# A change to a kernel

A Trainium2 kernel in raw Bass. Each change is traced through the code before it is run; then its result is given, and at the end why.

## The inputs

The reference program's inputs, by name, type and shape:

~~~text
x: float32 [16, 64, 256]
ctx_2048: float32 [16, 64, 256]
L0_xattn_w_in: float32 [192, 64]
L0_xattn_b_in: float32 [192]
L0_xattn_w_out: float32 [64, 64]
L0_xattn_b_out: float32 [64]
L0_xattn_w_ct: float32 [64, 64]
L0_xattn_b_ct: float32 [64]
L0_ffn_gate_w: float32 [8, 256]
L0_ffn_w1: float32 [8, 128, 256]
L0_ffn_w2: float32 [8, 256, 128]
L0_ffn_w3: float32 [8, 128, 256]
L0_ffn_ws1: float32 [128, 256]
L0_ffn_ws2: float32 [256, 128]
L0_ffn_ws3: float32 [128, 256]
~~~

## The kernel

This version passes the check below. Parts that the changes do not touch are left out, as marked.

~~~python
from contextlib import ExitStack
import concourse.bass as bass
from concourse import mybir
F32 = mybir.dt.float32
BF16 = mybir.dt.bfloat16
U32 = mybir.dt.uint32
ALU = mybir.AluOpType
ACT = mybir.ActivationFunctionType
P = 128
B, C, T = 16, 64, 256
PAIRS = B * C // P
HALVES = 4 * PAIRS
H, D = 8, 8
HG = 4
BAND = 64
W = P + BAND
NE, INTER = 8, 128
PARTS = 3
SPAN = PARTS * D
MROW = 96
EPS = 1e-5
NEG = -3.0e38
SLOTS = 5
LOADS = 3
TURNS = 2 * PARTS - 1
LOOP_LO, LOOP_HI = 2, PAIRS - 2
def experts_of(s):
    return [NE] if s == 0 else [2 * s - 2, 2 * s - 1]
class Link:
    def __init__(self, eng, sem):
        self.eng, self.sem, self.base, self.n = eng, sem, 0, 0
    def __call__(self, ins):
        self.n += 1
        ins.then_inc(self.sem, 1)
        return self.n
    def wait(self, n=None, wait_ge=None):
        (wait_ge or type(self.eng).wait_ge)(self.eng, self.sem, self.base + (n or self.n))
    def enter(self, i, per):
        self.start, self.per = self.base + self.n, per
        self.base, self.n = (i - LOOP_LO) * per + self.start, 0
    def leave(self):
        assert self.n == self.per, f"{self.n} links in an iteration"
        self.base, self.n = self.start + (LOOP_HI - LOOP_LO) * self.per, 0
HELD = {mybir.EngineType.SP: "sync", mybir.EngineType.Pool: "pool", mybir.EngineType.DVE: "vector", mybir.EngineType.PE: "tensor",
        mybir.EngineType.Activation: "scalar"}
def build(nc, x, ctx_in, w_qkT, b_qk, w_vT, b_v, w_oT, b_o, w_ct, b_ct, gate_wT, w1T, w3T, w2T, ws1T, ws3T, ws2T, out):
    with ExitStack() as st:
        def sb(name, shape, dt=F32):
            return st.enter_context(nc.sbuf_tensor(name, shape, dt))
        def ps(name, shape):
            return st.enter_context(nc.psum_tensor(name, shape, F32))
        def sem(name):
            return st.enter_context(nc.semaphore(name))
# ... lines 54 to 59 left out
        q_dram = nc.dram_tensor("q_parts", (2, PARTS, D * H, T), BF16, kind="Internal").ap()
        k_dram = nc.dram_tensor("k_parts", (2, TURNS, D * H, T), BF16, kind="Internal").ap()
        wqk = sb("wqk", [P, 2, P])
        bqk = sb("bqk", [P, 2])
        wv = sb("wv", [P, P])
        bv = sb("bv", [P, 2, P])
        wo = sb("wo", [P, 2, C])
        wct = sb("wct", [P, P])
        bct = sb("bct", [P, 1])
        gw = sb("gw", [P, 2, NE])
        w1 = sb("w1", [P, 2, (NE + 1) * INTER])
        w3 = sb("w3", [P, 2, (NE + 1) * INTER])
        w2 = sb("w2", [P, NE + 1, T])
# ... lines 73 to 83 left out
        qs = sb("qs", [P, 4, HG, T], BF16)
        ks = sb("ks", [P, 4, HG, T], BF16)
# ... lines 86 to 114 left out
        NAMES = """x_in ctx_in w_qk_in w_v_in w_o_in w_ct_in w_gate_in w_ffn_in parts_out row_in crow_in out_done
# ... lines 116 to 121 left out
        S = {n: sem(n) for n in NAMES}
        loaded = [sem(f"loaded{j}") for j in range(4)]
        def hold(eng, sem, value):
            eng.wait_ge(sem, value).then_inc(S["held_" + HELD[eng.engine]], 1)
        def wait(eng, s, r, value, alone=False):
            i, low = r
            if value(low) > 0:
                (hold if alone or eng.engine == mybir.EngineType.SP else type(eng).wait_ge)(eng, S[s] if isinstance(s, str) else s, value(i))
        def run(eng, body, link=None, per=0):
            for i in range(-1, LOOP_LO):
                body((i, i))
            with eng.Fori(LOOP_LO, LOOP_HI) as i:
                if link:
                    link.enter(i, per)
                body((i, LOOP_LO))
                if link:
                    link.leave()
            for i in range(LOOP_HI, PAIRS + 2):
                body((i, i))
        def has_half(k):
            return 0 <= k < HALVES
        def has_pair(p):
            return 0 <= p < PAIRS
        block = st.enter_context(nc.Block())
        @block.sync
        def _(sp):
            sp.dma_start(xin[:, :], x[0:P, :]).then_inc(S["x_in"], 16)
            sp.wait_ge(S["zeros_ready"], 2)
            for b in range(2):
                c = slice(C * b, C * b + C)
                for t in range(2):
                    sp.dma_start(wqk[c, t, c], w_qkT[:, C * t:C * t + C]).then_inc(S["w_qk_in"], 16)
                    sp.dma_start(bqk[c, t:t + 1], b_qk[C * t:C * t + C, :]).then_inc(S["w_qk_in"], 16)
            for b in range(2):
                c = slice(C * b, C * b + C)
                sp.dma_start(wv[c, c], w_vT).then_inc(S["w_v_in"], 16)
                for kt in range(2):
                    sp.dma_start(bv[:, kt, c], b_v.to_broadcast([P, C])).then_inc(S["w_v_in"], 16)
            def stacks(i, low, off):
                slot = off % 4
                b, hh = slot // 2, slot % 2
                pair = (i + off // 4, low + off // 4)
                wait(sp, "st_done", (i, low), lambda i: 4 * (4 * i + off - 4 + 1))
                wait(sp, "parts_out", pair, lambda p: 16 * 4 * (p + 1))
                if pair[1] == 0:
                    sp.wait_ge(S["zeros_ready"], 6)
                    sp.wait_ge(S["ks_ready"], 1)
                for dst, src, turn in ((qs, q_dram, 0), (ks, k_dram, D)):
                    v0 = src[b].rearrange("a (d h) t -> (a d) (h t)", h=H)[0:SPAN, HG * hh * T:HG * (hh + 1) * T]
                    three = bass.AP(tensor=v0.tensor, offset=v0.offset, ap=[[turn * H * T, PARTS], [H * T, SPAN], [1, HG * T]])
                    sp.dma_start(dst[0:PARTS * SPAN, slot, :, :].rearrange("r h t -> r (h t)"), three).then_inc(loaded[slot], 16)
                sp.dma_start(qs[MROW:MROW + PARTS, slot, :, :], zrows[:, :].rearrange("a (h t) -> a h t", h=HG)).then_inc(loaded[slot], 16)
            def body(r):
                i, low = r
                for j in range(4):
# ... lines 177 to 182 left out
                    if has_half(klow + 1):
                        off = j + 1
                        slot, par = off % 4, off % 2
                        wait(sp, "mt_ready", r, lambda i: 4 * i + off + 1)
                        dst = qs[MROW:MROW + PARTS, slot, :, :].rearrange("a h (q t) -> a (h q) t", q=2)
                        sp.dma_start(dst, mt[:, par, :]).then_inc(S["row_in"], 16)
                    if j == 1 and has_half(klow + 3):
                        stacks(i, low, j + 3)
                    if j == 2 and has_pair(low):
                        wait(sp, "x2_ready", r, lambda i: i)
                        sp.dma_start(ctx[:, :], ctx_in[bass.ds(i * P, P), :]).then_inc(S["ctx_in"], 16)
                        sp.dma_start(xres[:, :], x[bass.ds(i * P, P), :]).then_inc(S["ctx_in"], 16)
                    if j == 0 and has_pair(low + 1):
                        wait(sp, "parts_ready", r, lambda i: i + 2)
                        wait(sp, "dup_ready", r, lambda i: i + 2)
                        wait(sp, loaded[3], r, lambda i: 16 * LOADS * (i + 1))
                        for b in range(2):
                            for t, (dram, n) in enumerate(((q_dram, PARTS), (k_dram, TURNS))):
                                sp.dma_start(dram[b].rearrange("a r t -> r a t"),
                                             parts[C * b:C * b + C, t, 0:n, :]).then_inc(S["parts_out"], 16)
# ... lines 203 to 205 left out
                    if j == 3 and has_pair(low - 1):
                        wait(sp, "combt_ready", r, lambda i: i)
                        wait(sp, "cb_ready", r, lambda i: i - 1)
                        sp.dma_start(crow[:, :].rearrange("a (e t) -> a e t", e=NE), combT[:, :]).then_inc(S["crow_in"], 16)
            run(sp, body)
            sp.wait_ge(S["out_done"], 16 * PAIRS)
        @block.scalar
        def _(act):
            act.wait_ge(S["zeros_ready"], 4)
            for h in range(H):
                act.dma_start(wo[32 * (h % HG):32 * (h % HG) + D, h // HG, :], w_oT[D * h:D * h + D, :]).then_inc(S["w_o_in"], 16)
            act.dma_start(wo[D:D + 1, 0, :], b_o).then_inc(S["w_o_in"], 16)
            for b in range(2):
                c = slice(C * b, C * b + C)
                act.dma_start(wct[c, c], w_ct).then_inc(S["w_ct_in"], 16)
                act.dma_start(bct[c, :], b_ct).then_inc(S["w_ct_in"], 16)
            act.dma_start(gw[:, :, :], gate_wT.rearrange("(c p) e -> p c e", p=P)).then_inc(S["w_gate_in"], 16)
            for w_sb, big, shared in ((w1, w1T, ws1T), (w3, w3T, ws3T)):
                act.dma_start(w_sb[:, :, 0:NE * INTER], big.rearrange("(c p) e -> p c e", p=P)).then_inc(S["w_ffn_in"], 16)
                act.dma_start(w_sb[:, :, NE * INTER:], shared.rearrange("(c p) e -> p c e", p=P)).then_inc(S["w_ffn_in"], 16)
            act.dma_start(w2[:, 0:NE, :], w2T).then_inc(S["w_ffn_in"], 16)
            act.dma_start(w2[:, NE, :], ws2T).then_inc(S["w_ffn_in"], 16)
            def exp(r, j, n):
                i, low = r
                kt, g0 = n // 2, 2 * (n % 2)
                wait(act, "st_done", r, lambda i: 4 * (4 * i + j) + n + 1)
                if n == 0:
                    wait(act, "pv_done", r, lambda i: 4 * i + j - 1)
                act.activation(pt[:, j % 2, kt, g0:g0 + 2, :], st_ps[:, n % 2, 0:2 * W].rearrange("p (h w) -> p h w", h=2),
                               ACT.Exp, scale=float(D) ** -0.5).then_inc(S["exp_done"], 1)
            def max_rows(r, j):
                wait(act, "mt_done", r, lambda i: 4 * i + j + 2)
                if has_half(4 * r[1] + j):
                    wait(act, "st_done", r, lambda i: 4 * (4 * i + j) + 1)
                wait(act, "row_in", r, lambda i: 16 * (4 * i + j))
                act.copy(mt[:, (j + 1) % 2, :], st_ps[0:PARTS * 2 * HG, 0, 2 * W:]).then_inc(S["mt_ready"], 1)
            def tanh(r, o, s):
                n = len(experts_of(s)) * P
                wait(act, "up_done", r, lambda i: SLOTS * (i + o) + s + 1)
                wait(act, "hidden_ready", r, lambda i: SLOTS * (i + o) + s)
                act.activation(th[:, 0:n], h_ps[:, 0:n], ACT.Tanh, scale=0.5).then_inc(S["tanh_done"], 1)
            def body(r):
                i, low = r
                mid, tail, new = has_pair(low - 1), has_pair(low - 2), has_pair(low + 1)
                for j in range(4):
# ... lines 251 to 258 left out
                    if j == 0 and new:
                        wait(act, "qk_done", r, lambda i: i + 2)
                        wait(act, "parts_out", r, lambda i: 16 * 4 * (i + 1))
                        for t in range(2):
                            act.activation(parts[:, t, 0, :], m_ps[:, T * t:T * t + T], ACT.Identity,
                                           bias=bqk[:, t:t + 1]).then_inc(S["part1_ready"], 1)
                    if here:
                        exp(r, j, 1)
# ... lines 267 to 286 left out
                    if j == 2 and mid:
                        wait(act, "gt_done", r, lambda i: i)
                        act.copy(gT[:, :], m_ps[0:NE, 0:P]).then_inc(S["gt_ready"], 1)
                        tanh(r, -1, 0)
                    if j == 3 and mid:
                        tanh(r, -1, 2)
                        wait(act, "combt_done", r, lambda i: i)
                        wait(act, "crow_in", r, lambda i: 16 * (i - 1))
                        act.copy(combT[:, :], m_ps[0:NE, 0:P]).then_inc(S["combt_ready"], 1)
                    if here:
                        exp(r, j, 3)
# ... lines 298 to 301 left out
            run(act, body)
        @block.gpsimd
        def _(pool):
            link = Link(pool, S["pool_link"])
            link(pool.memset(mhalf[:, :], -0.5))
            link.wait()
            def constants():
                link(pool.memset(ks[:, :, :, :].rearrange("p a b c -> p (a b c)").bitcast(U32), 0))
                link(pool.memset(ident[:, :], 0.0))
                link(pool.memset(identb[:, :], 0.0))
                link(pool.memset(band[:, :, :], 0.0))
                link.wait()
                pool.memset(ks[MROW:MROW + PARTS, :, :, :], -1.0).then_inc(S["ks_ready"], 1)
                pool.wait_ge(S["ks_ready"], 1)
                for sign in (1, -1):
                    for t in range(2):
                        link(pool.affine_select(out=band[:, t, :], in_=band[:, t, :], compare_op=ALU.is_ge, fill=NEG,
                                                base=BAND + sign * (BAND - P) * t, pattern=[[sign, W]],
                                                channel_multiplier=-sign))
                    link.wait()
                for t in (ident, identb):
                    pool.affine_select(out=t[:, :], in_=t[:, :], compare_op=ALU.not_equal, fill=1.0, base=0,
                                       pattern=[[-1, P]], channel_multiplier=1).then_inc(S["ident_ready"], 1)
            def normalize(r, p, n, src, ve, nm, rs, dst, used):
                wait(pool, f"ve{n}_ready", r, lambda i: i + p + 1)
                pool.tensor_tensor(rs[:, :], ve[:, :], mhalf[:, :], ALU.pow).then_inc(S[f"rs{n}_ready"], 1)
                wait(pool, used, r, lambda i: i + p)
                wait(pool, f"rs{n}_ready", r, lambda i: i + p + 1, alone=True)
                pool.tensor_scalar(dst[:, :], src[:, :], nm[:, 0:1], rs[:, 0:1], ALU.add,
                                   ALU.mult).then_inc(S["xn_ready" if n == 1 else "xn2_ready"], 1)
            def band_cut(r, j, kt):
                wait(pool, "exp_done", r, lambda i: 4 * (4 * i + j) + 2 * kt + 2, alone=True)
                edge = BAND * (1 + kt)
                low_side = pt[:, j % 2, kt, :, 0:edge]
                high_side = pt[:, j % 2, kt, :, edge:W]
                pool.affine_select(out=low_side, in_=low_side, compare_op=ALU.is_ge, fill=0.0,
                                   base=BAND - BAND * kt, pattern=[[0, HG], [1, edge]],
                                   channel_multiplier=-1).then_inc(S["band_done"], 1)
                pool.affine_select(out=high_side, in_=high_side, compare_op=ALU.is_ge, fill=0.0,
                                   base=BAND + BAND * kt - edge, pattern=[[0, HG], [-1, W - edge]],
                                   channel_multiplier=1).then_inc(S["band_done"], 1)
            def spread(r, o):
                wait(pool, "gated_ready", r, lambda i: 4 * (i + o))
                wait(pool, "crow_in", r, lambda i: 16 * (i + o + 1), alone=True)
                pool.partition_broadcast(cb[:, :], crow[:, :], P).then_inc(S["cb_ready"], 1)
            def weigh(r, o, s):
                e0 = experts_of(s)[0]
                if s == 1:
                    wait(pool, "cb_ready", r, lambda i: i + o + 1)
                wait(pool, "hidden_ready", r, lambda i: SLOTS * (i + o) + s + 1)
                wait(pool, "down_done", r, lambda i: SLOTS * (i + o) + s - 1)
                pool.tensor_tensor(gwt[:, s % 2, :, :].rearrange("p e t -> p (e t)"), g[:, s % 2, :],
                                   cb[:, e0 * P:(e0 + 2) * P], ALU.mult).then_inc(S["gated_ready"], 1)
            def body(r):
                i, low = r
                mid, tail = has_pair(low - 1), has_pair(low - 2)
                for j in range(4):
                    here = has_half(4 * low + j)
                    if j == 0 and low == -1:
                        normalize(r, 1, 1, xin, ve1, nm1, rs1, xn, "v_done")
                        constants()
                    if j == 0 and tail:
                        weigh(r, -2, 1)
                    if j == 1 and tail:
                        weigh(r, -2, 3)
                    if here:
                        band_cut(r, j, 0)
                    if j == 0 and has_pair(low + 1):
                        wait(pool, "parts_out", r, lambda i: 16 * 4 * (i + 1))
                        wait(pool, "part2_ready", r, lambda i: i + 2)
                        pool.tensor_tensor(parts[:, :, 2, :], rest[:, :, :], parts[:, :, 1, :],
                                           ALU.subtract).then_inc(S["parts_ready"], 1)
                    if j == 0 and tail:
                        weigh(r, -2, 2)
                    if j == 1 and mid:
                        normalize(r, -1, 2, x2, ve2, nm2, rs2, xn2, "xt_done")
                    if j == 1 and tail:
                        weigh(r, -2, 4)
                    if j == 3 and has_pair(low + 2):
# ... lines 381 to 383 left out
                    if j == 3 and mid:
                        spread(r, -1)
            run(pool, body)
        @block.vector
        def _(dve):
            link = Link(dve, S["dve_link"])
            dve.memset(wqk[:, :, :], 0.0).then_inc(S["zeros_ready"], 1)
            dve.memset(wv[:, :], 0.0).then_inc(S["zeros_ready"], 1)
            dve.memset(wo[:, :, :], 0.0).then_inc(S["zeros_ready"], 1)
            dve.memset(wct[:, :], 0.0).then_inc(S["zeros_ready"], 1)
            dve.memset(zrows[:, :].bitcast(U32), 0).then_inc(S["zeros_ready"], 1)
            def norm_stats(src, stat, mv, ve, nm, ready):
                link(dve.bn_stats(stat[:, :], src[:, :]))
                link.wait(wait_ge=hold)
                link(dve.bn_aggr(mv[:, :], stat[:, :]))
                link.wait()
                dve.tensor_scalar(nm[:, :], mv[:, 0:1], -1.0, None, ALU.mult)
                dve.tensor_scalar(ve[:, :], mv[:, 1:2], EPS, None, ALU.add).then_inc(S[ready], 1)
            def row_max(r, j, n):
                qt = n // 2
                wait(dve, "s_done", r, lambda i: 4 * (4 * i + j + 2) + n + 1, alone=True)
                for hd in range(2):
                    col = 2 * (2 * (n % 2) + hd) + qt
                    ins = dve.tensor_tensor_reduce(masked[:, 2 * n + hd, :], s_ps[:, n % 2, W * hd:W * hd + W], band[:, qt, :], 1.0, NEG,
                                                   ALU.add, ALU.max, mx[:, j % 2, col:col + 1])
                ins.then_inc(S["max_done"], 1)
            def max_head(r, j):
                wait(dve, "mt_done", r, lambda i: 4 * i + j + 1)
                wait(dve, "max_done", r, lambda i: 4 * (4 * i + j + 3))
                dve.tensor_copy(mparts[:, j % 2, 0, :], mx[:, j % 2, :]).then_inc(S["head_ready"], 1)
            def max_part(r, j, step):
                q = j % 2
                if step == 0:
                    wait(dve, "mparts_ready", r, lambda i: 4 * i + j + 2)
                    wait(dve, "head_ready", r, lambda i: 4 * i + j + 3)
                    dve.tensor_tensor(mrest[:, :], mx[:, q, :], mparts[:, q, 0, :], ALU.subtract).then_inc(S["mrest_ready"], 1)
                if step == 1:
                    wait(dve, "mrest_ready", r, lambda i: 4 * i + j + 3)
                    dve.tensor_copy(mparts[:, q, 1, :], mrest[:, :]).then_inc(S["mid_ready"], 1)
                if step == 2:
                    wait(dve, "mid_ready", r, lambda i: 4 * i + j + 3)
                    dve.tensor_tensor(mparts[:, q, 2, :], mrest[:, :], mparts[:, q, 1, :], ALU.subtract).then_inc(S["mparts_ready"], 1)
            def divide_turn(r, b, p):
                wait(dve, "pv_done", r, lambda i: 4 * (i + p) + 2 * b + 2)
                dve.transpose(o1[:, :, :].rearrange("p a b -> p (a b)"), pv_ps[:, :]).then_inc(S["pv_read"], 1)
            def divide_recip(r, b, p):
                wait(dve, "pv_read", r, lambda i: 2 * (i + p) + b + 1)
                link(dve.reciprocal(rden[:, :], o1[:, :, D]))
            def divide(r, b, p):
                link(dve.tensor_tensor(o2[:, :, 0:D], o1[:, :, 0:D], rden[:, :].unsqueeze(2).to_broadcast([P, 16, D]), ALU.mult))
            def divide_back(r, b, p):
                wait(dve, "o_done", r, lambda i: i + p)
                dve.transpose(oT[:, b, :], o2[:, :, :].rearrange("p a b -> p (a b)")).then_inc(S["oT_ready"], 1)
            def hidden(r, o, s):
                n = len(experts_of(s)) * P
                wait(dve, "tanh_done", r, lambda i: SLOTS * (i + o) + s + 1)
                link(dve.scalar_tensor_tensor(out=u[:, 0:n], in0=th[:, 0:n], scalar=1.0, in1=h_ps[:, 0:n],
                                              op0=ALU.add, op1=ALU.mult))
                link.wait()
                if s == 0:
                    wait(dve, "down_done", r, lambda i: SLOTS * (i + o))
                    dst = gwt[:, 0, 0, :]
                else:
                    wait(dve, "gated_ready", r, lambda i: 4 * (i + o) + max(s - 2, 0))
                    dst = g[:, s % 2, 0:n]
                dve.scalar_tensor_tensor(out=dst, in0=u[:, 0:n], scalar=0.5, in1=h_ps[:, 2 * P:2 * P + n],
                                         op0=ALU.mult, op1=ALU.mult).then_inc(S["hidden_ready"], 1)
            def first_rest(r):
                wait(dve, "part1_ready", r, lambda i: 2 * (i + 2))
                wait(dve, "parts_ready", r, lambda i: i + 1)
                for t in range(2):
                    ins = dve.scalar_tensor_tensor(out=rest[:, t, :], in0=m_ps[:, T * t:T * t + T],
                                                   scalar=bqk[:, t:t + 1], in1=parts[:, t, 0, :],
                                                   op0=ALU.add, op1=ALU.subtract)
                ins.then_inc(S["rest_ready"], 1)
            def part_copies(r):
                wait(dve, "part2_ready", r, lambda i: i + 2)
                wait(dve, "parts_out", r, lambda i: 16 * 4 * (i + 1))
                dve.tensor_copy(parts[:, 1, PARTS:TURNS, :], parts[:, 1, 0:TURNS - PARTS, :]).then_inc(S["dup_ready"], 1)
            def next_v(r):
                if r[1] == -1:
                    dve.wait_ge(S["w_v_in"], 16 * 6)
                wait(dve, "v_done", r, lambda i: i + 2)
                wait(dve, "v_ready", r, lambda i: i + 1)
                dve.tensor_tensor(vnext[:, :, :].rearrange("p a d -> p (a d)"), m_ps[:, 0:2 * P],
                                  bv[:, :, :].rearrange("p a d -> p (a d)"), ALU.add).then_inc(S["vnext_ready"], 1)
            def gate(r):
                wait(dve, "ctx_in", r, lambda i: 32 * i)
                wait(dve, "ct_done", r, lambda i: i - 1)
                wait(dve, "o_done", r, lambda i: i)
                dve.scalar_tensor_tensor(out=y[:, :], in0=m_ps[:, 0:T], scalar=0.0, in1=ctx[:, :],
                                         op0=ALU.max, op1=ALU.mult).then_inc(S["y_ready"], 1)
            def residual(r):
                if r[1] == 1:
                    dve.wait_ge(S["w_ct_in"], 16 * 4)
                wait(dve, "x2k_ready", r, lambda i: i - 1)
                wait(dve, "xn2_ready", r, lambda i: i - 1)
                wait(dve, "ct_done", r, lambda i: i)
                dve.scalar_tensor_tensor(out=x2[:, :], in0=m_ps[:, 0:T], scalar=bct[:, 0:1], in1=xres[:, :],
                                         op0=ALU.add, op1=ALU.add).then_inc(S["x2_ready"], 1)
                wait(dve, "x2_ready", r, lambda i: i)
                norm_stats(x2, stat2, mv2, ve2, nm2, "ve2_ready")
            def result(r):
                wait(dve, "x2k_ready", r, lambda i: i - 1)
                wait(dve, "out_done", r, lambda i: 16 * (i - 2))
                wait(dve, "down_done", r, lambda i: SLOTS * (i - 1))
                dve.tensor_tensor(res[:, :], y_ps[:, 0:T], x2k[:, :], ALU.add).then_inc(S["res_ready"], 1)
            def body(r):
                i, low = r
                mid, tail, new = has_pair(low - 1), has_pair(low - 2), has_pair(low + 1)
                for j in range(4):
                    ahead = has_half(4 * low + j + 2)
                    b, p = {0: (1, -1), 3: (0, 0)}.get(j, (0, -99))
                    ends = has_pair(low + p)
                    if ahead:
                        row_max(r, j, 0)
                    if j == 0 and low == -1:
                        dve.wait_ge(S["x_in"], 16)
                        norm_stats(xin, stat1, mv1, ve1, nm1, "ve1_ready")
                        dve.memset(qs[:, :, :, :].rearrange("p a b c -> p (a b c)").bitcast(U32), 0).then_inc(S["zeros_ready"], 1)
                        dve.memset(v[:, :, :, :, :], 1.0).then_inc(S["consts_ready"], 1)
                        dve.memset(o2[:, :, :], 1.0).then_inc(S["consts_ready"], 1)
                        for e in range(NE):
                            dve.memset(iota8[:, e:e + 1], float(e)).then_inc(S["consts_ready"], 1)
                        dve.wait_ge(S["consts_ready"], 2 + NE)
                        dve.wait_ge(S["ident_ready"], 2)
                        dve.wait_ge(S["w_qk_in"], 16 * 8)
                    if j == 0 and ahead:
                        row_max(r, j, 1)
                    if j == 0 and new:
                        first_rest(r)
                    if j == 3 and mid:
                        wait(dve, "gexp_ready", r, lambda i: i)
# ... lines 517 to 576 left out
                    if j == 0 and new:
                        part_copies(r)
                    if ahead:
                        max_part(r, j, 2)
                    if j == 0 and tail:
                        hidden(r, -2, 3)
                    if j == 0 and new:
                        next_v(r)
                    if j == 1 and tail:
                        hidden(r, -2, 4)
                    if j == 2 and mid:
                        hidden(r, -1, 0)
                        wait(dve, "g_done", r, lambda i: i, alone=True)
                        link(dve.max(gtop[:, :], m_ps[:, 0:NE]))
                        link.wait()
                        dve.tensor_scalar(gdif[:, :], m_ps[:, 0:NE], gtop[:, 0:1], None,
                                          ALU.subtract).then_inc(S["gdif_ready"], 1)
                    if j == 3 and mid:
# ... lines 595 to 597 left out
        def _(pe):
            def scores(r, j, n):
                slot, qt, g0 = (j + 2) % 4, n // 2, 2 * (n % 2)
                if n == 0:
                    wait(pe, loaded[slot], r, lambda i: 16 * LOADS * (i + (j + 2) // 4 + 1))
                wait(pe, "max_done", r, lambda i: 4 * (4 * i + j + 2) + n - 1)
                for hd in range(2):
                    ins = pe.matmul(s_ps[:, n % 2, W * hd:W * hd + W], qs[:, slot, g0 + hd, P * qt:P * qt + P],
                                    ks[:, slot, g0 + hd, BAND * qt:BAND * qt + W], start=True, stop=True)
                ins.then_inc(S["s_done"], 1)
            def scores_t(r, j, n):
# ... lines 609 to 614 left out
                for hd in range(2):
                    ins = pe.matmul(st_ps[:, n % 2, W * hd:W * hd + W], ks[:, j, g0 + hd, P * kt:P * kt + P],
                                    qs[:, j, g0 + hd, BAND * kt:BAND * kt + W], start=True, stop=True)
                ins.then_inc(S["st_done"], 1)
            def turn_max(r, j):
                wait(pe, "exp_done", r, lambda i: 4 * (4 * i + j) - 1)
                wait(pe, "mt_ready", r, lambda i: 4 * i + j + 1)
                wait(pe, "mparts_ready", r, lambda i: 4 * i + j + 2)
                pe.matmul(st_ps[0:PARTS * 2 * HG, 0, 2 * W:], mparts[:, (j + 1) % 2, :, :].rearrange("p a b -> p (a b)"), identb[:, :],
                          start=True, stop=True).then_inc(S["mt_done"], 1)
            def probs_v(r, j, kt):
                slot = (j - 1) % 4
                b, hh = slot // 2, slot % 2
                wait(pe, "band_done", r, lambda i: 4 * (4 * i + j - 1) + 2 * kt + 2)
                if kt == 0:
                    wait(pe, "v_ready", r, lambda i: i + (j + 3) // 4)
                    if hh == 0:
                        wait(pe, "pv_read", r, lambda i: (4 * i + j - 1) // 2 if isinstance(i, int) else 2 * i + (j - 1) // 2)
                for gq in range(HG):
                    ins = pe.matmul(pv_ps[32 * gq:32 * gq + 32, T * hh + BAND * kt:T * hh + BAND * kt + W],
                                    v[:, kt, b, HG * hh + gq, :], pt[:, (j - 1) % 2, kt, gq, :],
                                    start=(kt == 0), stop=(kt == 1), skip_group_check=True)
                if kt == 1:
                    ins.then_inc(S["pv_done"], 1)
            def up(r, o, s):
                es = experts_of(s)
                wait(pe, "hidden_ready", r, lambda i: SLOTS * (i + o) + s)
                if s == 0:
                    wait(pe, "xt_ready", r, lambda i: i + o + 1)
                    if r[1] + o == 0:
                        pe.wait_ge(S["w_ffn_in"], 16 * 6)
                for t, w in enumerate((w1, w3)):
                    for n, e in enumerate(es):
                        c0 = (2 * t + n) * P
                        for c in range(2):
                            ins = pe.matmul(h_ps[:, c0:c0 + P], w[:, c, e * INTER:(e + 1) * INTER], xn2T[:, c, :],
                                            start=(c == 0), stop=(c == 1))
                ins.then_inc(S["up_done"], 1)
            def down(r, o, s):
# ... lines 654 to 659 left out
                for n, e in enumerate(es):
                    ins = pe.matmul(y_ps[:, 0:T], gwt[:, s % 2, n, :], w2[:, e, :],
                                    start=(s == 0), stop=(s == SLOTS - 1 and n == 1))
                ins.then_inc(S["down_done"], 1)
            def qk(r):
                wait(pe, "combt_ready", r, lambda i: i - 1)
                if r[1] == -1:
                    pe.wait_ge(S["w_qk_in"], 16 * 8)
                wait(pe, "xn_ready", r, lambda i: i + 2)
                for t in range(2):
                    ins = pe.matmul(m_ps[:, T * t:T * t + T], wqk[:, t, :], xn[:, :], start=True, stop=True)
                ins.then_inc(S["qk_done"], 1)
            def project_v(r):
                wait(pe, "part1_ready", r, lambda i: 2 * (i + 2))
                wait(pe, "rest_ready", r, lambda i: i + 2)
                if r[1] == -1:
                    pe.wait_ge(S["w_v_in"], 16 * 6)
                for kt in range(2):
                    ins = pe.matmul(m_ps[:, P * kt:P * kt + P], xn[:, P * kt:P * kt + P], wv[:, :], start=True, stop=True)
                ins.then_inc(S["v_done"], 1)
            def project_o(r):
                wait(pe, "vnext_ready", r, lambda i: min(i + 2, PAIRS) if isinstance(i, int) else i + 2)
                if r[1] == 1:
                    pe.wait_ge(S["w_o_in"], 16 * 9)
                wait(pe, "oT_ready", r, lambda i: 2 * i)
                for b in range(2):
                    for hh in range(2):
                        ins = pe.matmul(m_ps[C * b:C * b + C, 0:T], wo[:, hh, :], oT[:, b, T * hh:T * hh + T],
                                        start=(hh == 0), stop=(hh == 1))
                ins.then_inc(S["o_done"], 1)
            def project_ct(r):
                if r[1] == 1:
                    pe.wait_ge(S["w_ct_in"], 16 * 4)
                wait(pe, "y_ready", r, lambda i: i)
                pe.matmul(m_ps[:, 0:T], wct[:, :], y[:, :], start=True, stop=True).then_inc(S["ct_done"], 1)
            def turn_x(r):
                wait(pe, "x2_ready", r, lambda i: i)
                wait(pe, "xn2_ready", r, lambda i: i)
                for c in range(2):
                    ins = pe.transpose(m_ps[:, P * c:P * c + P], xn2[:, P * c:P * c + P], ident[:, :])
                ins.then_inc(S["xt_done"], 1)
            def logits(r):
                if r[1] == 1:
                    pe.wait_ge(S["w_gate_in"], 16)
                wait(pe, "xt_ready", r, lambda i: i)
                for c in range(2):
                    ins = pe.matmul(m_ps[0:NE, 0:P], gw[:, c, :], xn2T[:, c, :], start=(c == 0), stop=(c == 1))
                ins.then_inc(S["gt_done"], 1)
            def turn_logits(r):
                wait(pe, "gt_ready", r, lambda i: i, alone=True)
                pe.transpose(m_ps[:, 0:NE], gT[:, :], ident[0:NE, 0:NE]).then_inc(S["g_done"], 1)
            def turn_comb(r):
                wait(pe, "gdif_ready", r, lambda i: i)
                wait(pe, "comb_ready", r, lambda i: i)
                pe.transpose(m_ps[0:NE, 0:P], comb[:, :], ident[:, :]).then_inc(S["combt_done"], 1)
            def body(r):
                i, low = r
# ... lines 717 to 719 left out
                    def s(n):
                        if ahead:
                            scores(r, j, n)
                    def t(n):
                        if here:
                            scores_t(r, j, n)
                    def pv(*kts):
                        if back:
                            for kt in kts:
                                probs_v(r, j, kt)
# ... lines 730 to 791 left out
                        t(2)
                        s(3)
                        if mid:
                            up(r, -1, 2)
                            turn_comb(r)
                        t(3)
            pe.wait_ge(S["ident_ready"], 2)
            run(pe, body)
DVE_LINKS = 21
_IN = ["x", "ctx_in", "w_qkT", "b_qk", "w_vT", "b_v", "w_oT", "b_o", "w_ct", "b_ct", "gate_wT", "w1T", "w3T", "w2T",
       "ws1T", "ws3T", "ws2T"]
def kernel(x, ctx_2048, L0_xattn_w_in, L0_xattn_b_in, L0_xattn_w_out, L0_xattn_b_out, L0_xattn_w_ct, L0_xattn_b_ct,
           L0_ffn_gate_w, L0_ffn_w1, L0_ffn_w2, L0_ffn_w3, L0_ffn_ws1, L0_ffn_ws2, L0_ffn_ws3):
    import numpy as np
    import concourse.bacc as bacc
    from concourse.bass_utils import run_bass_kernel_spmd
    a = {k: np.asarray(t) for k, t in locals().items() if k not in ("np", "bacc", "run_bass_kernel_spmd")}
    w_in, b_in = a["L0_xattn_w_in"], a["L0_xattn_b_in"]
    w_qk = w_in[:2 * C].reshape(2, H, D, C).transpose(3, 0, 2, 1).reshape(C, 2 * C)
    b_qk = b_in[:2 * C].reshape(2, H, D).transpose(0, 2, 1).reshape(2 * C, 1)
    ins = {
        "x": a["x"].reshape(B * C, T), "ctx_in": a["ctx_2048"].reshape(B * C, T),
        "w_qkT": w_qk, "b_qk": b_qk,
        "w_vT": w_in[2 * C:].T, "b_v": b_in[2 * C:].reshape(1, C),
        "w_oT": a["L0_xattn_w_out"].T, "b_o": a["L0_xattn_b_out"].reshape(1, C),
        "w_ct": a["L0_xattn_w_ct"], "b_ct": a["L0_xattn_b_ct"].reshape(C, 1),
        "gate_wT": a["L0_ffn_gate_w"].T,
        "w1T": a["L0_ffn_w1"].transpose(2, 0, 1).reshape(T, NE * INTER),
        "w3T": a["L0_ffn_w3"].transpose(2, 0, 1).reshape(T, NE * INTER),
        "w2T": a["L0_ffn_w2"].transpose(2, 0, 1),
        "ws1T": a["L0_ffn_ws1"].T, "ws3T": a["L0_ffn_ws3"].T, "ws2T": a["L0_ffn_ws2"].T,
    }
    nc = bacc.Bacc("TRN2", target_bir_lowering=False, num_devices=1)
    arrays, args = {}, []
    for name in _IN:
        t = np.ascontiguousarray(ins[name])
        arrays[f"in_{name}"] = t
        args.append(nc.dram_tensor(f"in_{name}", t.shape, mybir.dt.from_np(t.dtype), kind="ExternalInput").ap())
    args.append(nc.dram_tensor("out_0", (B * C, T), F32, kind="ExternalOutput").ap())
    build(nc, *args)
    r = run_bass_kernel_spmd(nc, [arrays], core_ids=[0])
    return r.results[0]["out_0"].reshape(B, C, T)
~~~

## The check

Each version is built for the chip and then run in the instruction-level simulator with its race detector on. The run must end, and the outputs must be finite and agree with the reference within bounds. A version can fail by a data race, a semaphore race, a deadlock, NaN or inf, wrong values, a read of memory that it has not written, or a refusal by the build. The simulator fills memory that was never written with NaN and refuses most reads of bytes that still belong to an earlier tile. The race detector takes semaphore waits and drains, with what follows from them, as order. Queue order serves between TensorE's matmuls and transposes, except in the row-tile case below; on another engine it does not order a compute instruction's write after an earlier compute instruction's read, whatever the distance. It also counts as data races, when nothing orders them, two engines on one PSUM bank and 32-partition quadrant, reads included; two matmuls from different row tiles of one tiling mode into one bank and quadrant; and two Pool instructions in which different Q7 cores both read or both write the same 16 partitions, the cores being counted from each operand's start partition. A wait on an engine's compute instruction covers its earlier compute instructions. Most reads of SBUF or PSUM bytes last written under another tensor's name are refused, padding included.

## Change 1, to the kernel above

~~~diff
--- before.py
+++ after.py
@@ -43,7 +43,7 @@
         self.base, self.n = self.start + (LOOP_HI - LOOP_LO) * self.per, 0
 HELD = {mybir.EngineType.SP: "sync", mybir.EngineType.Pool: "pool", mybir.EngineType.DVE: "vector", mybir.EngineType.PE: "tensor",
         mybir.EngineType.Activation: "scalar"}
-def build(nc, x, ctx_in, w_qkT, b_qk, w_vT, b_v, w_oT, b_o, w_ct, b_ct, gate_wT, w1T, w3T, w2T, ws1T, ws3T, ws2T, out):
+def build(nc, x, ctx_in, w_qk, b_qk, w_v, b_v, w_o, w_ct, b_ct, w_gate, w_1, w_3, w_2, out):
     with ExitStack() as st:
         def sb(name, shape, dt=F32):
             return st.enter_context(nc.sbuf_tensor(name, shape, dt))
@@ -146,17 +146,18 @@
         @block.sync
         def _(sp):
             sp.dma_start(xin[:, :], x[0:P, :]).then_inc(S["x_in"], 16)
-            sp.wait_ge(S["zeros_ready"], 2)
-            for b in range(2):
-                c = slice(C * b, C * b + C)
-                for t in range(2):
-                    sp.dma_start(wqk[c, t, c], w_qkT[:, C * t:C * t + C]).then_inc(S["w_qk_in"], 16)
-                    sp.dma_start(bqk[c, t:t + 1], b_qk[C * t:C * t + C, :]).then_inc(S["w_qk_in"], 16)
-            for b in range(2):
-                c = slice(C * b, C * b + C)
-                sp.dma_start(wv[c, c], w_vT).then_inc(S["w_v_in"], 16)
-                for kt in range(2):
-                    sp.dma_start(bv[:, kt, c], b_v.to_broadcast([P, C])).then_inc(S["w_v_in"], 16)
+            sp.dma_start(wqk[:, :, :], w_qk).then_inc(S["w_qk_in"], 16)
+            sp.dma_start(bqk[:, :], b_qk).then_inc(S["w_qk_in"], 16)
+            sp.dma_start(wv[:, :], w_v).then_inc(S["w_v_in"], 16)
+            sp.dma_start(bv[:, :, :], b_v.to_broadcast([P, 2 * P])).then_inc(S["w_v_in"], 16)
+            sp.dma_start(w1[:, :, :], w_1.rearrange("(c p) e -> p c e", p=P)).then_inc(S["w_ffn_in"], 16)
+            def later_weights():
+                sp.dma_start(wo[:, :, :], w_o).then_inc(S["w_o_in"], 16)
+                sp.dma_start(wct[:, :], w_ct).then_inc(S["w_ct_in"], 16)
+                sp.dma_start(bct[:, :], b_ct).then_inc(S["w_ct_in"], 16)
+                sp.dma_start(gw[:, :, :], w_gate.rearrange("(c p) e -> p c e", p=P)).then_inc(S["w_gate_in"], 16)
+                sp.dma_start(w3[:, :, :], w_3.rearrange("(c p) e -> p c e", p=P)).then_inc(S["w_ffn_in"], 16)
+                sp.dma_start(w2[:, :, :], w_2).then_inc(S["w_ffn_in"], 16)
             def stacks(i, low, off):
                 slot = off % 4
                 b, hh = slot // 2, slot % 2
@@ -164,8 +165,8 @@
                 wait(sp, "st_done", (i, low), lambda i: 4 * (4 * i + off - 4 + 1))
                 wait(sp, "parts_out", pair, lambda p: 16 * 4 * (p + 1))
                 if pair[1] == 0:
-                    sp.wait_ge(S["zeros_ready"], 6)
-                    sp.wait_ge(S["ks_ready"], 1)
+                    sp.wait_ge(S["zeros_ready"], 2 + slot // 2)
+                    sp.wait_ge(S["ks_ready"], 1 + slot // 2)
                 for dst, src, turn in ((qs, q_dram, 0), (ks, k_dram, D)):
                     v0 = src[b].rearrange("a (d h) t -> (a d) (h t)", h=H)[0:SPAN, HG * hh * T:HG * (hh + 1) * T]
                     three = bass.AP(tensor=v0.tensor, offset=v0.offset, ap=[[turn * H * T, PARTS], [H * T, SPAN], [1, HG * T]])
@@ -188,6 +189,8 @@
                         sp.dma_start(dst, mt[:, par, :]).then_inc(S["row_in"], 16)
                     if j == 1 and has_half(klow + 3):
                         stacks(i, low, j + 3)
+                    if j == 2 and low == -1:
+                        later_weights()
                     if j == 2 and has_pair(low):
                         wait(sp, "x2_ready", r, lambda i: i)
                         sp.dma_start(ctx[:, :], ctx_in[bass.ds(i * P, P), :]).then_inc(S["ctx_in"], 16)
@@ -211,20 +214,6 @@
             sp.wait_ge(S["out_done"], 16 * PAIRS)
         @block.scalar
         def _(act):
-            act.wait_ge(S["zeros_ready"], 4)
-            for h in range(H):
-                act.dma_start(wo[32 * (h % HG):32 * (h % HG) + D, h // HG, :], w_oT[D * h:D * h + D, :]).then_inc(S["w_o_in"], 16)
-            act.dma_start(wo[D:D + 1, 0, :], b_o).then_inc(S["w_o_in"], 16)
-            for b in range(2):
-                c = slice(C * b, C * b + C)
-                act.dma_start(wct[c, c], w_ct).then_inc(S["w_ct_in"], 16)
-                act.dma_start(bct[c, :], b_ct).then_inc(S["w_ct_in"], 16)
-            act.dma_start(gw[:, :, :], gate_wT.rearrange("(c p) e -> p c e", p=P)).then_inc(S["w_gate_in"], 16)
-            for w_sb, big, shared in ((w1, w1T, ws1T), (w3, w3T, ws3T)):
-                act.dma_start(w_sb[:, :, 0:NE * INTER], big.rearrange("(c p) e -> p c e", p=P)).then_inc(S["w_ffn_in"], 16)
-                act.dma_start(w_sb[:, :, NE * INTER:], shared.rearrange("(c p) e -> p c e", p=P)).then_inc(S["w_ffn_in"], 16)
-            act.dma_start(w2[:, 0:NE, :], w2T).then_inc(S["w_ffn_in"], 16)
-            act.dma_start(w2[:, NE, :], ws2T).then_inc(S["w_ffn_in"], 16)
             def exp(r, j, n):
                 i, low = r
                 kt, g0 = n // 2, 2 * (n % 2)
@@ -305,14 +294,15 @@
             link = Link(pool, S["pool_link"])
             link(pool.memset(mhalf[:, :], -0.5))
             link.wait()
+            def zero_keys(half):
+                two = slice(2 * half, 2 * half + 2)
+                link(pool.memset(ks[:, two, :, :].rearrange("p a b c -> p (a b c)").bitcast(U32), 0))
+                return lambda: pool.memset(ks[MROW:MROW + PARTS, two, :, :], -1.0).then_inc(S["ks_ready"], 1)
             def constants():
-                link(pool.memset(ks[:, :, :, :].rearrange("p a b c -> p (a b c)").bitcast(U32), 0))
                 link(pool.memset(ident[:, :], 0.0))
                 link(pool.memset(identb[:, :], 0.0))
                 link(pool.memset(band[:, :, :], 0.0))
                 link.wait()
-                pool.memset(ks[MROW:MROW + PARTS, :, :, :], -1.0).then_inc(S["ks_ready"], 1)
-                pool.wait_ge(S["ks_ready"], 1)
                 for sign in (1, -1):
                     for t in range(2):
                         link(pool.affine_select(out=band[:, t, :], in_=band[:, t, :], compare_op=ALU.is_ge, fill=NEG,
@@ -358,8 +348,12 @@
                 for j in range(4):
                     here = has_half(4 * low + j)
                     if j == 0 and low == -1:
+                        minus = zero_keys(0)
                         normalize(r, 1, 1, xin, ve1, nm1, rs1, xn, "v_done")
                         constants()
+                        pool.wait_ge(S["ident_ready"], 2)
+                        minus()
+                        pool.wait_ge(S["ks_ready"], 1)
                     if j == 0 and tail:
                         weigh(r, -2, 1)
                     if j == 1 and tail:
@@ -371,6 +365,11 @@
                         wait(pool, "part2_ready", r, lambda i: i + 2)
                         pool.tensor_tensor(parts[:, :, 2, :], rest[:, :, :], parts[:, :, 1, :],
                                            ALU.subtract).then_inc(S["parts_ready"], 1)
+                    if j == 0 and low == -1:
+                        minus = zero_keys(1)
+                        link.wait()
+                        minus()
+                        pool.wait_ge(S["ks_ready"], 2)
                     if j == 0 and tail:
                         weigh(r, -2, 2)
                     if j == 1 and mid:
@@ -387,11 +386,10 @@
         @block.vector
         def _(dve):
             link = Link(dve, S["dve_link"])
-            dve.memset(wqk[:, :, :], 0.0).then_inc(S["zeros_ready"], 1)
-            dve.memset(wv[:, :], 0.0).then_inc(S["zeros_ready"], 1)
-            dve.memset(wo[:, :, :], 0.0).then_inc(S["zeros_ready"], 1)
-            dve.memset(wct[:, :], 0.0).then_inc(S["zeros_ready"], 1)
             dve.memset(zrows[:, :].bitcast(U32), 0).then_inc(S["zeros_ready"], 1)
+            def zero_queries(half):
+                two = slice(2 * half, 2 * half + 2)
+                dve.memset(qs[:, two, :, :].rearrange("p a b c -> p (a b c)").bitcast(U32), 0).then_inc(S["zeros_ready"], 1)
             def norm_stats(src, stat, mv, ve, nm, ready):
                 link(dve.bn_stats(stat[:, :], src[:, :]))
                 link.wait(wait_ge=hold)
@@ -462,7 +460,7 @@
                 dve.tensor_copy(parts[:, 1, PARTS:TURNS, :], parts[:, 1, 0:TURNS - PARTS, :]).then_inc(S["dup_ready"], 1)
             def next_v(r):
                 if r[1] == -1:
-                    dve.wait_ge(S["w_v_in"], 16 * 6)
+                    dve.wait_ge(S["w_v_in"], 32)
                 wait(dve, "v_done", r, lambda i: i + 2)
                 wait(dve, "v_ready", r, lambda i: i + 1)
                 dve.tensor_tensor(vnext[:, :, :].rearrange("p a d -> p (a d)"), m_ps[:, 0:2 * P],
@@ -475,7 +473,7 @@
                                          op0=ALU.max, op1=ALU.mult).then_inc(S["y_ready"], 1)
             def residual(r):
                 if r[1] == 1:
-                    dve.wait_ge(S["w_ct_in"], 16 * 4)
+                    dve.wait_ge(S["w_ct_in"], 32)
                 wait(dve, "x2k_ready", r, lambda i: i - 1)
                 wait(dve, "xn2_ready", r, lambda i: i - 1)
                 wait(dve, "ct_done", r, lambda i: i)
@@ -498,16 +496,14 @@
                     if ahead:
                         row_max(r, j, 0)
                     if j == 0 and low == -1:
+                        zero_queries(0)
                         dve.wait_ge(S["x_in"], 16)
                         norm_stats(xin, stat1, mv1, ve1, nm1, "ve1_ready")
-                        dve.memset(qs[:, :, :, :].rearrange("p a b c -> p (a b c)").bitcast(U32), 0).then_inc(S["zeros_ready"], 1)
                         dve.memset(v[:, :, :, :, :], 1.0).then_inc(S["consts_ready"], 1)
                         dve.memset(o2[:, :, :], 1.0).then_inc(S["consts_ready"], 1)
                         for e in range(NE):
                             dve.memset(iota8[:, e:e + 1], float(e)).then_inc(S["consts_ready"], 1)
-                        dve.wait_ge(S["consts_ready"], 2 + NE)
-                        dve.wait_ge(S["ident_ready"], 2)
-                        dve.wait_ge(S["w_qk_in"], 16 * 8)
+                        dve.wait_ge(S["w_qk_in"], 32)
                     if j == 0 and ahead:
                         row_max(r, j, 1)
                     if j == 0 and new:
@@ -580,8 +576,13 @@
                         max_part(r, j, 2)
                     if j == 0 and tail:
                         hidden(r, -2, 3)
+                    if j == 0 and low == -1:
+                        dve.wait_ge(S["consts_ready"], 2 + NE)
                     if j == 0 and new:
                         next_v(r)
+                    if j == 0 and low == -1:
+                        zero_queries(1)
+                        dve.wait_ge(S["ident_ready"], 2)
                     if j == 1 and tail:
                         hidden(r, -2, 4)
                     if j == 2 and mid:
@@ -619,6 +620,8 @@
             def turn_max(r, j):
                 wait(pe, "exp_done", r, lambda i: 4 * (4 * i + j) - 1)
                 wait(pe, "mt_ready", r, lambda i: 4 * i + j + 1)
+                if r[1] == -1:
+                    pe.wait_ge(S["ident_ready"], 2)
                 wait(pe, "mparts_ready", r, lambda i: 4 * i + j + 2)
                 pe.matmul(st_ps[0:PARTS * 2 * HG, 0, 2 * W:], mparts[:, (j + 1) % 2, :, :].rearrange("p a b -> p (a b)"), identb[:, :],
                           start=True, stop=True).then_inc(S["mt_done"], 1)
@@ -642,7 +645,7 @@
                 if s == 0:
                     wait(pe, "xt_ready", r, lambda i: i + o + 1)
                     if r[1] + o == 0:
-                        pe.wait_ge(S["w_ffn_in"], 16 * 6)
+                        pe.wait_ge(S["w_ffn_in"], 48)
                 for t, w in enumerate((w1, w3)):
                     for n, e in enumerate(es):
                         c0 = (2 * t + n) * P
@@ -664,7 +667,7 @@
             def qk(r):
                 wait(pe, "combt_ready", r, lambda i: i - 1)
                 if r[1] == -1:
-                    pe.wait_ge(S["w_qk_in"], 16 * 8)
+                    pe.wait_ge(S["w_qk_in"], 32)
                 wait(pe, "xn_ready", r, lambda i: i + 2)
                 for t in range(2):
                     ins = pe.matmul(m_ps[:, T * t:T * t + T], wqk[:, t, :], xn[:, :], start=True, stop=True)
@@ -673,14 +676,14 @@
                 wait(pe, "part1_ready", r, lambda i: 2 * (i + 2))
                 wait(pe, "rest_ready", r, lambda i: i + 2)
                 if r[1] == -1:
-                    pe.wait_ge(S["w_v_in"], 16 * 6)
+                    pe.wait_ge(S["w_v_in"], 32)
                 for kt in range(2):
                     ins = pe.matmul(m_ps[:, P * kt:P * kt + P], xn[:, P * kt:P * kt + P], wv[:, :], start=True, stop=True)
                 ins.then_inc(S["v_done"], 1)
             def project_o(r):
                 wait(pe, "vnext_ready", r, lambda i: min(i + 2, PAIRS) if isinstance(i, int) else i + 2)
                 if r[1] == 1:
-                    pe.wait_ge(S["w_o_in"], 16 * 9)
+                    pe.wait_ge(S["w_o_in"], 16)
                 wait(pe, "oT_ready", r, lambda i: 2 * i)
                 for b in range(2):
                     for hh in range(2):
@@ -689,7 +692,7 @@
                 ins.then_inc(S["o_done"], 1)
             def project_ct(r):
                 if r[1] == 1:
-                    pe.wait_ge(S["w_ct_in"], 16 * 4)
+                    pe.wait_ge(S["w_ct_in"], 32)
                 wait(pe, "y_ready", r, lambda i: i)
                 pe.matmul(m_ps[:, 0:T], wct[:, :], y[:, :], start=True, stop=True).then_inc(S["ct_done"], 1)
             def turn_x(r):
@@ -795,11 +798,9 @@
                             up(r, -1, 2)
                             turn_comb(r)
                         t(3)
-            pe.wait_ge(S["ident_ready"], 2)
             run(pe, body)
 DVE_LINKS = 21
-_IN = ["x", "ctx_in", "w_qkT", "b_qk", "w_vT", "b_v", "w_oT", "b_o", "w_ct", "b_ct", "gate_wT", "w1T", "w3T", "w2T",
-       "ws1T", "ws3T", "ws2T"]
+_IN = ["x", "ctx_in", "w_qk", "b_qk", "w_v", "b_v", "w_o", "w_ct", "b_ct", "w_gate", "w_1", "w_3", "w_2"]
 def kernel(x, ctx_2048, L0_xattn_w_in, L0_xattn_b_in, L0_xattn_w_out, L0_xattn_b_out, L0_xattn_w_ct, L0_xattn_b_ct,
            L0_ffn_gate_w, L0_ffn_w1, L0_ffn_w2, L0_ffn_w3, L0_ffn_ws1, L0_ffn_ws2, L0_ffn_ws3):
     import numpy as np
@@ -807,19 +808,24 @@
     from concourse.bass_utils import run_bass_kernel_spmd
     a = {k: np.asarray(t) for k, t in locals().items() if k not in ("np", "bacc", "run_bass_kernel_spmd")}
     w_in, b_in = a["L0_xattn_w_in"], a["L0_xattn_b_in"]
-    w_qk = w_in[:2 * C].reshape(2, H, D, C).transpose(3, 0, 2, 1).reshape(C, 2 * C)
-    b_qk = b_in[:2 * C].reshape(2, H, D).transpose(0, 2, 1).reshape(2 * C, 1)
+    def twice(m):
+        z = np.zeros_like(m)
+        return np.block([[m, z], [z, m]])
+    q_k = w_in[:2 * C].reshape(2, H, D, C).transpose(0, 3, 2, 1).reshape(2, C, C)
+    b_qk = b_in[:2 * C].reshape(2, H, D).transpose(2, 1, 0).reshape(C, 2)
+    w_o = np.zeros((HG, 32, 2, C), w_in.dtype)
+    w_o[:, :D] = a["L0_xattn_w_out"].T.reshape(2, HG, D, C).transpose(1, 2, 0, 3)
+    w_o[0, D, 0] = a["L0_xattn_b_out"]
     ins = {
         "x": a["x"].reshape(B * C, T), "ctx_in": a["ctx_2048"].reshape(B * C, T),
-        "w_qkT": w_qk, "b_qk": b_qk,
-        "w_vT": w_in[2 * C:].T, "b_v": b_in[2 * C:].reshape(1, C),
-        "w_oT": a["L0_xattn_w_out"].T, "b_o": a["L0_xattn_b_out"].reshape(1, C),
-        "w_ct": a["L0_xattn_w_ct"], "b_ct": a["L0_xattn_b_ct"].reshape(C, 1),
-        "gate_wT": a["L0_ffn_gate_w"].T,
-        "w1T": a["L0_ffn_w1"].transpose(2, 0, 1).reshape(T, NE * INTER),
-        "w3T": a["L0_ffn_w3"].transpose(2, 0, 1).reshape(T, NE * INTER),
-        "w2T": a["L0_ffn_w2"].transpose(2, 0, 1),
-        "ws1T": a["L0_ffn_ws1"].T, "ws3T": a["L0_ffn_ws3"].T, "ws2T": a["L0_ffn_ws2"].T,
+        "w_qk": np.stack([twice(q_k[0]), twice(q_k[1])], axis=1), "b_qk": np.concatenate([b_qk, b_qk]),
+        "w_v": twice(w_in[2 * C:].T), "b_v": np.tile(b_in[2 * C:], 4).reshape(1, 2 * P),
+        "w_o": w_o.reshape(P, 2, C),
+        "w_ct": twice(a["L0_xattn_w_ct"]), "b_ct": np.tile(a["L0_xattn_b_ct"], 2).reshape(P, 1),
+        "w_gate": a["L0_ffn_gate_w"].T,
+        "w_1": np.concatenate([a["L0_ffn_w1"].transpose(2, 0, 1).reshape(T, NE * INTER), a["L0_ffn_ws1"].T], axis=1),
+        "w_3": np.concatenate([a["L0_ffn_w3"].transpose(2, 0, 1).reshape(T, NE * INTER), a["L0_ffn_ws3"].T], axis=1),
+        "w_2": np.concatenate([a["L0_ffn_w2"].transpose(2, 0, 1), a["L0_ffn_ws2"].T[:, None]], axis=1),
     }
     nc = bacc.Bacc("TRN2", target_bir_lowering=False, num_devices=1)
     arrays, args = {}, []
~~~

### Trace

1. Hunks in order.
- `build` takes pre-packed weights.
- SP head: five whole-tile DMAs (`wqk`, `bqk`, `wv`, `bv`, `w1`); the `zeros_ready >= 2` wait goes; `later_weights` holds `wo`, `wct`, `bct`, `gw`, `w3`, `w2`.
- `stacks`: `zeros_ready >= 2 + slot // 2`, `ks_ready >= 1 + slot // 2`.
- SP body: `later_weights()` at `low == -1`, `j == 2`.
- ACT head: all DMAs and the `zeros_ready >= 4` wait go.
- Pool: `zero_keys(half)`; `constants` loses the `ks` memsets and the `ks_ready` wait; both halves are placed at `low == -1`, `j == 0`.
- DVE: four weight memsets go; `zero_queries(half)`; weight waits recounted; `consts_ready` and `ident_ready` waits move later.
- PE: the `ident_ready` wait moves into `turn_max`; weight waits recounted.
- Host: `_IN` and packing.

2. Weight counts. `w_qk_in`: 2 DMAs, 32. `w_v_in`: 2, 32. `w_o_in`: 1, 16. `w_ct_in`: 2, 32. `w_gate_in`: 1, 16. `w_ffn_in`: `w1`, `w3`, `w2`, 48. Each printed wait asks for the full total, so no partial count can meet it. ACT's read of `bqk` follows `qk_done`, and `qk` waits `w_qk_in >= 32`. Each weight tile is now written whole by one DMA, which makes the removed memsets unnecessary.

3. Does the `bv` DMA have legal shapes? Before: `bv[:, kt, c]`, a `[128, 64]` view, from `b_v.to_broadcast([P, C])`, both of rank 2. After: destination `bv[:, :, :]` is `[128, 2, 128]`, source `b_v.to_broadcast([P, 2 * P])` is `[128, 256]`. The element counts agree, 256 per partition, and the destination row is contiguous, but the ranks are 3 and 2. Every other printed DMA pairs equal shapes: `zrows` is rearranged to `a h t` for `qs`, `crow` to `a e t` for `combT`, `dst` to `r (h t)` for `three`. `next_v` flattens `bv` with `p a d -> p (a d)`; the new DMA does not. Whether `dma_start` accepts unequal ranks the Trainium skill does not say. The suspicion stays open as a possible refusal and is not established by the printed lines. The other new pairs match: `w_qk` `[128,2,128]`, `b_qk` `[128,2]`, `w_1` rearranged `[128,2,1152]`, `w_o` `[128,2,64]`, `w_2` `[128,9,256]`.

4. Host layout. Old `wqk[64b+c, t, 64b+8d+h] = w_in[t,h,d,c]`; `transpose(0,3,2,1)` gives `[t,c,d,h]`, and `twice` places it on both diagonal blocks. `b_qk` is `[d,h,t]`, row `8d+h`, column `t`, repeated for `b`. `b_v` tiled 4 times fills `kt` 0 and 1, `b` 0 and 1. For `wo`, old row `32*(h%4)+d`, plane `h//4`; new `[hh,g,d,c]` transposed to `[g,d,hh,c]` lands at row `32g+d`, plane `hh`, with `h = 4hh+g`; the bias sits at row 8, plane 0. All values agree.

5. `zeros_ready` is incremented only by DVE: `zrows` 1, `zero_queries(0)` 2, `zero_queries(1)` 3. Slots 0 and 1 lie in `qs[:, 0:2]` and wait 2; slots 2 and 3 wait 3. A wait covers earlier DVE instructions, so `zrows` is covered. The printed call at `low = -1`, `j = 1` has `off = 4`, slot 0, `pair[1] = -1 + 1 = 0`, so the waits are emitted; any half 0 to 3 has `pair[1] == 0`. `ks_ready` is 1 after `minus` of half 0 and 2 after half 1, matching the same split.

6. Can the new waits close a cycle? `zero_queries(1)` comes after `next_v`, which waits `v_done >= 1`; `project_v` needs `part1_ready >= 2`, `rest_ready >= 1`, `w_v_in`, none of which hangs on `stacks`. Its place against `scores` in the PE body is left out, as are the other `stacks` calls. At `j = 0`, `low = -1`, `ahead` is `has_half(-2)`, false, so DVE's `j = 0` block has no `row_max`. Pool's half 1 follows `parts_ready` and waits only on its own link and its own `ks_ready`. SP reaches `later_weights` after `stacks` of slot 0; the first consumers are at `i >= 1`. No cycle appears.

7. Pool neighbours at `low = -1`. Link counts: `mhalf` 1 (waited), `ks` zero of half 0 is 2, `ident`, `identb`, `band` 3 to 5, waited at 5; selects 6 and 7, waited; 8 and 9, waited. So `minus()` over `ks[96:99, 0:2]` follows the zeroing through the wait at 5. `minus` starts at partition 96, so core 0 writes partitions that core 6 writes in full-width instructions; it must be fenced both ways. Before it: `pool.wait_ge(S["ident_ready"], 2)` covers the last select and all earlier Pool work. After it: `ks_ready >= 1`. Half 1: zero is link 10, `link.wait()` covers it and the `parts` subtract, then `minus()`, then `ks_ready >= 2`. Both are fenced. The zero memsets, `normalize` and the subtract all start at partition 0, with the same core per partition.

8. The moved `consts_ready` wait. Between the memsets of `v`, `o2`, `iota8` and the new place stand `first_rest` and `part_copies`, which touch `rest`, `parts`, `m_ps`, `bqk`. The wait precedes `next_v`, so `vnext_ready` still carries it to whoever fills `v`; that writer is left out. `o2` is first touched at `i = 0`, `iota8` no earlier than a `mid` trip. The count 10 equals 2 + 8.

9. `band` on DVE. First `row_max` needs `4*low + j + 2 >= 0`, so `j = 2`; `dve.wait_ge(S["ident_ready"], 2)` stands at the end of `j = 0` and covers the four `band` selects, which are earlier on Pool.

10. `ident` on PE. `identb` is read in `turn_max`, which at `low = -1` turns half `4i + j + 1 = 0` at `j = 3`; ACT's `max_rows` waits `mt_done >= 1` for that half, and the new wait is emitted there. It is also reached through `mparts_ready`, which follows DVE's wait. `ident` is read by transposes on `mid` trips, later in PE's stream. `qk` and `project_v` read neither.

11. `qs` zeroing against readers. `zero_queries(1)` writes slots 2 and 3; `scores` waits `loaded[slot]`, whose DMAs follow `zeros_ready >= 3`. The `row_in` DMA into `qs[96:99, slot]` is issued by SP after `mt_ready`, downstream of `scores` on that slot. Rows 72 to 95 and 99 to 127 get their zeros under the names `qs` and `ks` before any matmul that reads them. The removed ACT wait guarded only the removed DMAs. `DVE_LINKS` is untouched, since no DVE link is added.

12. Weighing. Counts, layout, ordering and progress close on printed lines. The riskiest new access is the partition-96 `minus()` memset, closed by `pool.wait_ge(S["ident_ready"], 2)`, `link.wait()` and the two `ks_ready` waits. The one open point is the rank mismatch of the `bv` DMA in step 3; a refusal there would come at build time, ahead of everything, but it rests on builder behaviour that nothing printed settles. The forecast is a pass, with that refusal as the main risk.

Verdict before the run: it passes the check (chance of passing: 60 in 100).

### Result

The version passed the check.

## Why change 1 passed

A near version failed with a data race:

~~~text
RaceCondition: Serialization hazard (Pool instruction with Q7 core 0 writing SBUF partitions 96-111 then Pool instruction with Q7 core 6 writing SBUF partitions 96-111): the earlier instruction is Pool instruction #22 and engine Pool is only synchronized with Pool instructions through #21 when the current instruction issues; two Q7 cores both reading, or both writing, the same 16 SBUF partitions at the same time can corrupt data and hang the Pool engine (seen on trn2 hardware). Make the Pool engine wait for the earlier instruction's completion before it issues the current one.
Earlier instruction:
[cut]
~~~

From that version to this one:

~~~diff
--- before.py
+++ after.py
@@ -370,4 +370,5 @@
                         link.wait()
                         minus()
+                        pool.wait_ge(S["ks_ready"], 2)
                     if j == 0 and tail:
                         weigh(r, -2, 2)
~~~

The fragile spot is `minus()`, the memset of `ks[MROW:MROW + PARTS, two, :, :]`. It starts at partition 96. The check counts Q7 cores from each operand's start partition, so core 0 writes inside partitions 96-111, which core 6 writes in any 128-partition Pool instruction. The deciding rule comes from the check and the message: two cores both writing the same 16 partitions need a completion wait or an explicit drain between them. The Trainium skill's GPSIMD Engine Reference says consecutive Pool instructions are no barrier between cores.

The passing kernel fenced its single memset with `link.wait()` before and `pool.wait_ge(S["ks_ready"], 1)` after. The change splits it in two and fences each: `ident_ready >= 2` and `ks_ready >= 1` for half 0, `link.wait()` and `ks_ready >= 2` for half 1.

The near version lacked `pool.wait_ge(S["ks_ready"], 2)`. Pool was then synchronized through #21 but not #22, which fits `link.wait()` covering the zeroing (likely #21) and leaving the second `minus()` (likely #22) open. The later instruction is cut from the message; it is likely the next full-width Pool write. No chip run is shown: not run.

The trace in hindsight. One sentence of step 3 is false: "Every other printed DMA pairs equal shapes". In `stacks` the destination view `r (h t)` is `[72, 1024]`, of rank 2, while its source `three` is `[3, 24, 1024]`, of rank 3. The kernel that passed before the change already has that DMA, so unequal ranks alone were no ground to expect a refusal. Step 7 decided it, naming "then `minus()`, then `ks_ready >= 2`", the very line whose absence gave the near version's race; link counts 1 to 10 and the totals 32, 32, 16, 32, 16, 48 recount. Its scope was narrow: it argued writes only and did not see the left-out Pool lines at `j == 3`. The result settles step 3's doubt: the build accepted `bv[:, :, :]` from `b_v.to_broadcast([P, 2 * P])`. Steps 6, 8 and 10 rested partly on left-out lines: the PE body, the other `stacks` calls, the writer of `v` and where `turn_max` is called."}

To carry over. When a Pool instruction whose operand starts at a partition other than 0 is split, duplicated or moved, check that each copy has a Pool wait on completion or an explicit Pool drain both before it and after it, against its new full-width Pool neighbours, wherever different Q7 cores both read or both write the same 16 partitions.
